# Attention window mask moved from a PE score bias to a vector-engine multiply after the exponential, with a third probability buffer and a reordered score/value pipeline

A Trainium2 kernel in raw Bass, reviewed for correctness before it was run.

## The reference

~~~python
import numpy as np
import jax
import jax.numpy as jnp
def _softmax(x, axis=-1):
    return jax.nn.softmax(x, axis=axis)
def _gelu(x):
    return jax.nn.gelu(x, approximate=True)
def _silu(x):
    return jax.nn.silu(x)
def _sigmoid(x):
    return jax.nn.sigmoid(x)
def _layernorm(x, axis=-1, eps=1e-05):
    m = jnp.mean(x, axis=axis, keepdims=True)
    v = jnp.var(x, axis=axis, keepdims=True)
    return (x - m) / jnp.sqrt(v + eps)
def _scatter_add(tgt, idx, src, axis=0):
    return tgt.at[idx].add(src)
def _segment_sum(src, seg, n):
    return jax.ops.segment_sum(src, seg, n)
kernel_name = 'mk_adaln_d1_jaxref_r8_a389e4'
def setup_inputs(seed: int=0):
    np.random.seed(seed)
    _w = jnp.asarray
    def _L0_attn_setup():
        import jax, jax.numpy as jnp
        import numpy as np
        N_HEADS = 16
        WINDOW = 32
        def _sliding_window_bias(seq_len: int) -> jnp.ndarray:
            i = jnp.arange(seq_len)[:, None]
            j = jnp.arange(seq_len)[None, :]
            allowed = jnp.abs(i - j) <= WINDOW
            return jnp.where(allowed, 0.0, -jnp.inf).astype(jnp.float32)
        key = jax.random.key(seed)
        ks = jax.random.split(key, 6)
        B, S, D = (2, 256, 128)
        std = 0.02
        x = jax.random.normal(ks[0], (B, S, D), dtype=jnp.float32)
        wq = jax.random.normal(ks[1], (D, D), dtype=jnp.float32) * std
        wk = jax.random.normal(ks[2], (D, D), dtype=jnp.float32) * std
        wv = jax.random.normal(ks[3], (D, D), dtype=jnp.float32) * std
        wo = jax.random.normal(ks[4], (D, D), dtype=jnp.float32) * std
        bq = jnp.zeros((D,), jnp.float32)
        bk = jnp.zeros((D,), jnp.float32)
        bv = jnp.zeros((D,), jnp.float32)
        bo = jnp.zeros((D,), jnp.float32)
        return {'x': x, 'wq': wq, 'bq': bq, 'wk': wk, 'bk': bk, 'wv': wv, 'bv': bv, 'wo': wo, 'bo': bo}
    _L0_attn_in = _L0_attn_setup()
    def _L0_ffn_setup():
        import jax, jax.numpy as jnp
        import numpy as np
        DIM = 128
        HIDDEN = 128
        NUM_EXPERTS = 8
        TOP_K = 2
        key = jax.random.key(seed)
        ks = jax.random.split(key, 8)
        std = 0.02
        x = jax.random.normal(ks[0], (2, 128, DIM), dtype=jnp.float32)
        gate_w = jax.random.normal(ks[1], (NUM_EXPERTS, DIM), dtype=jnp.float32) * std
        w1 = jax.random.normal(ks[2], (NUM_EXPERTS, DIM, HIDDEN), dtype=jnp.float32) * std
        w2 = jax.random.normal(ks[3], (NUM_EXPERTS, HIDDEN, DIM), dtype=jnp.float32) * std
        w3 = jax.random.normal(ks[4], (NUM_EXPERTS, DIM, HIDDEN), dtype=jnp.float32) * std
        w1s = jax.random.normal(ks[5], (1, DIM, HIDDEN), dtype=jnp.float32) * std
        w2s = jax.random.normal(ks[6], (1, HIDDEN, DIM), dtype=jnp.float32) * std
        w3s = jax.random.normal(ks[7], (1, DIM, HIDDEN), dtype=jnp.float32) * std
        return {'x': x, 'gate_w': gate_w, 'w1': w1, 'w2': w2, 'w3': w3, 'w1s': w1s, 'w2s': w2s, 'w3s': w3s}
    _L0_ffn_in = _L0_ffn_setup()
    _L0_c = _w((lambda *s: np.random.randn(*s).astype(np.float32) * 0.05)(16, 128))
    _L0_wmod = _w((lambda *s: np.random.randn(*s).astype(np.float32) * 0.05)(128, 6 * 128) * 128 ** (-0.5))
    _d = {'L0_attn_x': _L0_attn_in['x'], 'L0_attn_wq': _L0_attn_in['wq'], 'L0_attn_bq': _L0_attn_in['bq'], 'L0_attn_wk': _L0_attn_in['wk'], 'L0_attn_bk': _L0_attn_in['bk'], 'L0_attn_wv': _L0_attn_in['wv'], 'L0_attn_bv': _L0_attn_in['bv'], 'L0_attn_wo': _L0_attn_in['wo'], 'L0_attn_bo': _L0_attn_in['bo'], 'L0_ffn_gate_w': _L0_ffn_in['gate_w'], 'L0_ffn_w1': _L0_ffn_in['w1'], 'L0_ffn_w2': _L0_ffn_in['w2'], 'L0_ffn_w3': _L0_ffn_in['w3'], 'L0_ffn_w1s': _L0_ffn_in['w1s'], 'L0_ffn_w2s': _L0_ffn_in['w2s'], 'L0_ffn_w3s': _L0_ffn_in['w3s'], 'L0_c': _L0_c, 'L0_wmod': _L0_wmod}
    _x0 = _d['L0_attn_x']
    _d['L0_attn_x'] = jax.random.normal(jax.random.fold_in(jax.random.key(seed), 1), (16, 512, 128), dtype=_x0.dtype)
    del _x0
    return _d
def reference(L0_attn_x, L0_attn_wq, L0_attn_bq, L0_attn_wk, L0_attn_bk, L0_attn_wv, L0_attn_bv, L0_attn_wo, L0_attn_bo, L0_ffn_gate_w, L0_ffn_w1, L0_ffn_w2, L0_ffn_w3, L0_ffn_w1s, L0_ffn_w2s, L0_ffn_w3s, L0_c, L0_wmod):
    def _L0_attn_ref(x, wq, bq, wk, bk, wv, bv, wo, bo):
        import jax, jax.numpy as jnp
        import numpy as np
        N_HEADS = 16
        WINDOW = 32
        def _sliding_window_bias(seq_len: int) -> jnp.ndarray:
            i = jnp.arange(seq_len)[:, None]
            j = jnp.arange(seq_len)[None, :]
            allowed = jnp.abs(i - j) <= WINDOW
            return jnp.where(allowed, 0.0, -jnp.inf).astype(jnp.float32)
        B, S, D = x.shape
        H = N_HEADS
        dh = D // H
        scale = dh ** (-0.5)
        q = (x @ wq.T + bq).reshape(B, S, H, dh).transpose(0, 2, 1, 3)
        k = (x @ wk.T + bk).reshape(B, S, H, dh).transpose(0, 2, 1, 3)
        v = (x @ wv.T + bv).reshape(B, S, H, dh).transpose(0, 2, 1, 3)
        scores = jnp.einsum('bhqd,bhkd->bhqk', q, k) * scale
        scores = scores + _sliding_window_bias(S)[None, None]
        attn = jax.nn.softmax(scores, axis=-1)
        out = jnp.einsum('bhqk,bhkd->bhqd', attn, v)
        out = out.transpose(0, 2, 1, 3).reshape(B, S, D)
        return out @ wo.T + bo
    def _L0_ffn_ref(x, gate_w, w1, w2, w3, w1s, w2s, w3s):
        import jax, jax.numpy as jnp
        import numpy as np
        DIM = 128
        HIDDEN = 128
        NUM_EXPERTS = 8
        TOP_K = 2
        bs, slen, dim = x.shape
        xt = x.reshape(bs * slen, dim)
        logits = xt @ gate_w.T
        scores = jax.nn.softmax(logits.astype(jnp.float32), axis=1).astype(x.dtype)
        top_scores, sel = jax.lax.top_k(scores, TOP_K)
        sel_flat = sel.reshape(-1)
        order = jnp.argsort(sel_flat, stable=True)
        top_scores_sorted = top_scores.reshape(-1)[order]
        token_idx = order // TOP_K
        eid = sel_flat[order]
        routed_in = xt[token_idx] * top_scores_sorted[:, None]
        out_routed = jnp.zeros_like(routed_in)
        for e in range(NUM_EXPERTS):
            m = (eid == e)[:, None]
            xe = jnp.where(m, routed_in, 0.0)
            h = jax.nn.silu(xe @ w1[e]) * (xe @ w3[e])
            out_routed = out_routed + jnp.where(m, h @ w2[e], 0.0)
        hs = jax.nn.silu(xt @ w1s[0]) * (xt @ w3s[0])
        out = hs @ w2s[0]
        out = out.at[token_idx].add(out_routed)
        return out.reshape(bs, slen, dim)
    x = L0_attn_x
    mod = (_silu(L0_c) @ L0_wmod).reshape(L0_c.shape[0], 6, 1, -1)
    sa, ca, ga, sb, cb, gb = (mod[:, 0], mod[:, 1], mod[:, 2], mod[:, 3], mod[:, 4], mod[:, 5])
    ga = (2 * (ga >= 0) - 1) * jnp.maximum(jnp.abs(ga), 0.25)
    gb = (2 * (gb >= 0) - 1) * jnp.maximum(jnp.abs(gb), 0.25)
    h = _layernorm(x, axis=-1) * (1 + ca) + sa
    x = x + ga * _L0_attn_ref(h, L0_attn_wq, L0_attn_bq, L0_attn_wk, L0_attn_bk, L0_attn_wv, L0_attn_bv, L0_attn_wo, L0_attn_bo)
    h = _layernorm(x, axis=-1) * (1 + cb) + sb
    x = x + gb * _L0_ffn_ref(h, L0_ffn_gate_w, L0_ffn_w1, L0_ffn_w2, L0_ffn_w3, L0_ffn_w1s, L0_ffn_w2s, L0_ffn_w3s)
    return x
_drawn_inputs = setup_inputs
def setup_inputs(seed=0):
    import zlib
    import numpy as np
    out = dict(_drawn_inputs(seed))
    spreads = {'L0_attn_bq': (0.0, 0.8),
     'L0_attn_bk': (0.0, 0.8),
     'L0_attn_bv': (0.0, 0.8),
     'L0_attn_bo': (0.0, 0.324)}
    factors = {'L0_attn_wq': 8.0,
     'L0_attn_wk': 8.0,
     'L0_attn_wv': 8.0,
     'L0_attn_wo': 8.0,
     'L0_ffn_gate_w': 8.0,
     'L0_ffn_w1': 8.0,
     'L0_ffn_w2': 8.0,
     'L0_ffn_w3': 8.0,
     'L0_ffn_w1s': 8.0,
     'L0_ffn_w2s': 8.0,
     'L0_ffn_w3s': 8.0}
    for name, (base, spread) in spreads.items():
        noise = np.random.default_rng([zlib.crc32(name.encode()), seed]).standard_normal(out[name].shape)
        drawn = base * np.exp(spread * noise) if base else spread * noise
        out[name] = jnp.asarray(drawn.astype(out[name].dtype))
    for name, factor in factors.items():
        out[name] = (out[name] * factor).astype(out[name].dtype)
    return out
~~~

## The kernel before

This version passed the check below.

Parts that the change does not touch are left out, as marked.

~~~python
import numpy as np
import concourse.bass as bass
from concourse import mybir
from contextlib import ExitStack
F32 = mybir.dt.float32
F32R = mybir.dt.float32r
BF16 = mybir.dt.bfloat16
U32 = mybir.dt.uint32
ALU = mybir.AluOpType
ACT = mybir.ActivationFunctionType
AX = mybir.AxisListType
B, S, D = 16, 512, 128
H, DH = 16, 8
HG, HJ = 4, 4
WIN = 32
NE = 8
SCALE = DH ** -0.5
EPS = 1e-5
NEG = -1e30
QB = 128
NQB = S // QB
MB = 32
MK = MB + 2 * WIN
NMB = S // MB
PB = 64
NPB = S // PB
SP_ = S + 2 * WIN
NSC = NPB * 2
NX = NE + 1
MROW = 24
FILL = {
    "maxima": (0, 1, 2, 3),
    "sums": (4,),
    "division": (5,),
    "norm": (6,),
    "features": (7,),
    "router": (8,),
}
CSPLIT = 2
def ln_sems(sem, name):
    return {k: sem(f"{name}_{k}") for k in ("bn", "ve", "rstd", "xn", "tr", "h", "hh", "hl")}
def build(nc, x, w13, w2, wqkv, wo, gate, bias, borow, cT, wmod, out):
    ctx = ExitStack()
    with ctx:
        def sb(name, shape, dt=F32):
            return ctx.enter_context(nc.sbuf_tensor(name, shape, dt))
        def sem(name):
            return ctx.enter_context(nc.semaphore(name))
        q_scr = nc.dram_tensor("q_scr", (HJ, 4, 32, S), F32, kind="Internal").ap()
        k_scr = nc.dram_tensor("k_scr", (HJ, 4, 32, S), F32, kind="Internal").ap()
        m_scr = nc.dram_tensor("m_scr", (B, 3, D), F32, kind="Internal").ap()
        s_scr = nc.dram_tensor("s_scr", (NQB * NE, QB), F32, kind="Internal").ap()
# ... lines 53 to 70 left out
        lowrow = sb("lowrow", [128, 1])
        rsel = sb("rsel", [128, NPB, 128], F32R)
        mhalf = sb("mhalf", [128, 1])
        zero = sb("zero", [128, 1])
        spare = sb("spare", [128, 1])
        iota8 = sb("iota8", [128, NE])
        mq = sb("mq", [128, 3, MK], BF16)
        mk = sb("mk", [128, 3, PB], BF16)
        xt = sb("xt", [128, NQB, D])
        xb = sb("xb", [128, NQB, D])
        xn = sb("xn", [128, NQB, D])
        def ln_tiles(name):
            return {"st": sb(name + "_st", [128, NQB, 6]), "mv": sb(name + "_mv", [128, NQB, 2]),
                    "ve": sb(name + "_ve", [128, NQB]), "rstd": sb(name + "_rstd", [128, NQB]),
                    "xn": xn, "h": sb(name + "_h", [128, S])}
        ln1, ln2 = ln_tiles("l1"), ln_tiles("l2")
        hhp = sb("hhp", [128, SP_], F32R)
        hlp = sb("hlp", [128, SP_], F32R)
        bqs = sb("bqs", [128, 1])
        qh, ql = sb("qh", [128, S], F32R), sb("ql", [128, S], F32R)
        kh, kl = sb("kh", [128, S], F32R), sb("kl", [128, S], F32R)
        vf = sb("vf", [128, SP_])
        v = sb("v", [128, NPB, 128])
        q4 = sb("q4", [128, HG, HJ, S], F32R)
        k4 = sb("k4", [128, HG, SP_], F32R)
        mx = sb("mx", [128, HG, NMB])
        mn = sb("mn", [128, HG, NMB], F32R)
        p = sb("p", [128, 2, H * PB])
        nm = sb("nm", [128, NPB, HJ, PB])
        rdh, rdx = sb("rdh", [128, HJ * PB], F32R), sb("rdx", [128, HJ * PB], F32R)
        rden_t = sb("rden", [128, HJ * PB])
        rden = rden_t[:]
        o = sb("o", [128, HJ, S])
        yt = sb("yt", [128, NQB, D])
        x2 = sb("x2", [128, NQB, D])
        h2h = sb("h2h", [128, S], F32R)
        h2l = sb("h2l", [128, S], F32R)
        rm, dl, ex = sb("rm", [128, NQB]), sb("dl", [128, NQB, NE]), sb("ex", [128, NQB, NE])
        es, er, sc = sb("es", [128, NQB]), sb("er", [128, NQB]), sb("sc", [128, NQB, NE])
        m8 = sb("m8", [128, NQB, 8])
# ... lines 111 to 132 left out
        ps = {n: ctx.enter_context(nc.psum_tensor(f"ps_{n}", [128, 512], F32))
              for n in ("S0", "S1", "PV", "A", "B", "Y", "M0", "M1")}
        sc_ps = (ps["S0"], ps["S1"])
        mx_ps = rb_ps = (ps["S0"], ps["S1"], ps["PV"], ps["M0"])
        ab_ps = {n: (ps["A"], ps["B"]) for n in range(NX)}
        ab_ps[2] = (ps["PV"], ps["M0"])
        ab_ps[7] = (ps["S0"], ps["S1"])
        w_in = sem("w_in")
        e_in = sem("e_in")
        cst = sem("cst")
        cst_all = sem("cst_all")
        z_in = sem("z_in")
        scr0 = sem("scr0")
        s_th, s_sl, s_mod, s_wom = sem("s_th"), sem("s_sl"), sem("s_mod"), sem("s_wom")
        s_wh, s_wl, s_w2, s_bo, s_md = sem("s_wh"), sem("s_wl"), sem("s_w2"), sem("s_bo"), sem("s_md")
        s_sv, s_mr, s_mw, s_ma = sem("s_sv"), sem("s_mr"), sem("s_mw"), sem("s_ma")
        l1, l2 = ln_sems(sem, "l1"), ln_sems(sem, "l2")
        x_in = sem("x_in")
        q_mm, k_mm, v_mm = sem("q_mm"), sem("k_mm"), sem("v_mm")
        vf_mm, vf_d, wg_d = sem("vf_mm"), sem("vf_d"), sem("wg_d")
        v_ev, s_bq = sem("v_ev"), sem("s_bq")
        q_h, k_h, q_l, k_l = sem("q_h"), sem("k_h"), sem("q_l"), sem("k_l")
        q_scr_w, k_scr_w, qk_in = sem("q_scr_w"), sem("k_scr_w"), sem("qk_in")
        ms_mm, mx_rd, mn_d, m_in = sem("ms_mm"), sem("mx_rd"), sem("mn_d"), sem("m_in")
        sc_mm, exp_d, pv_mm, nm_d = sem("sc_mm"), sem("exp_d"), sem("pv_mm"), sem("nm_d")
        rden_d, rdh_d, rdx_d, rb_mm, o_d = (sem(n) for n in ("rden_d", "rdh_d", "rdx_d", "rb_mm", "o_d"))
        xb_d, f_d = sem("xb_d"), sem("f_d")
        wo_mm, x2_d, x2c_d = sem("wo_mm"), sem("x2_d"), sem("x2c_d")
        g_mm, g_dl, g_ex, g_ch, sm_d = sem("g_mm"), sem("g_dl"), sem("g_ex"), sem("g_ch"), sem("sm_d")
        smt_mm, smt_cp, s_wr = sem("smt_mm"), sem("smt_cp"), sem("s_wr")
        s_in = [sem(f"s_in{k}") for k in range(NE // 2)]
        a_mm, b_mm, t_d, u_d, th_d, w_d, g_d = (sem(n) for n in ("a_mm", "b_mm", "t_d", "u_d", "th_d", "w_d", "g_d"))
        y_mm, fin_d, out_d = sem("y_mm"), sem("fin_d"), sem("out_d")
        IDENT, PLANES = 3, 5
        NG = 11
        block = ctx.enter_context(nc.Block())
        def fill(expert, b, place, first):
# ... lines 170 to 173 left out
        def pipeline(eng, body):
            body(0, True, False)
            with eng.Fori(1, B - 1) as i:
                body(i, False, False)
            body(B - 1, False, True)
        def col(tile, k, b):
            return tile[:, k, bass.ds(b, 1)]
        @block.sync
        def _(sp):
# ... lines 183 to 187 left out
            sp.dma_start(wof, wo).then_inc(w_in, 16)
            sp.dma_start(bob, borow.to_broadcast([B, D])).then_inc(w_in, 16)
            def load_x(b):
                if not (isinstance(b, int) and b == 0):
# ... lines 192 to 217 left out
            def put_max(b):
                sp.wait_ge(mn_d, b + 1)
                for gg in range(HG):
                    sp.dma_start(q4[MROW:MROW + 1, gg].rearrange("o j s -> o (j s)").bitcast(F32),
                                 mn[:, gg, :].bitcast(F32)).then_inc(m_in, 16)
            def spread_scores(b):
                sp.wait_ge(smt_cp, b + 1)
                sp.dma_start(s_scr, smT[:]).then_inc(s_wr, 16)
                sp.wait_ge(s_wr, 16 * b + 16)
# ... lines 227 to 230 left out
                for k in range(NE // 2):
                    if k == NE // 2 - 1 and not (isinstance(b, int) and b == 0):
                        sp.wait_ge(u_d, NX * b)
                    sp.dma_start(sbc[:, 2 * k:2 * k + 2, :].rearrange("p e s -> p (e s)"),
                                 src[:, 2 * k * S:2 * k * S + 2 * S].to_broadcast([128, 2 * S])).then_inc(s_in[k], 16)
            def store(b):
                sp.wait_ge(fin_d, b + 1)
# ... lines 238 to 267 left out
        def _(pool):
            made = [0]
            def const(ins):
                made[0] += 1
                ins.then_inc(cst, 1)
                pool.wait_ge(cst, made[0])
            def keep(tile, pattern, base, cm, op=ALU.is_ge, val=NEG):
                const(nc.gpsimd.affine_select(out=tile, in_=tile, compare_op=op, fill=val, base=base,
                                              pattern=pattern, channel_multiplier=cm))
# ... lines 277 to 280 left out
            def gate_wo(b, first):
# ... lines 282 to 286 left out
                nc.gpsimd.tensor_tensor(womg[:], wom[:], mall[:, bass.ds(b, 1), 0, :].to_broadcast([128, HJ, D]),
                                        ALU.mult).then_inc(wg_d, 1)
            def add_bias(b, first):
                if first:
# ... lines 291 to 297 left out
            def low_h1(b):
                pool.wait_ge(l1["hh"], b + 1)
                nc.gpsimd.tensor_tensor(hlp[:, WIN:WIN + S], ln1["h"][:], hhp[:, WIN:WIN + S].bitcast(F32),
                                        ALU.subtract).then_inc(l1["hl"], 1)
            def low_h2(b):
                pool.wait_ge(l2["hh"], b + 1)
                nc.gpsimd.tensor_tensor(h2l[:], ln2["h"][:], h2h[:].bitcast(F32), ALU.subtract).then_inc(l2["hl"], 1)
            def finish(b):
                pool.wait_ge(f_d, b + 1)
                nc.gpsimd.tensor_tensor(yt[:], yt[:], x2c[:], ALU.add).then_inc(fin_d, 1)
            def keep_x2(b, first):
                pool.wait_ge(x2_d, 2 * b + 2)
                if not first:
                    pool.wait_ge(fin_d, b)
                nc.gpsimd.tensor_tensor(x2c[:].rearrange("p a d -> p (a d)"), x2[:].rearrange("p a d -> p (a d)"),
                                        zero[:].to_broadcast([128, S]), ALU.add).then_inc(x2c_d, 1)
            def expert(b, n, first):
                pool.wait_ge(u_d, NX * b + n + 1)
                nc.gpsimd.tensor_tensor(u[:, n % 2], t[:, n % 2], u[:, n % 2], ALU.mult).then_inc(w_d, 1)
            nc.gpsimd.memset(mhalf[:], -0.5).then_inc(out_d, 16)
            const(nc.gpsimd.memset(ident[:], 0.0))
            keep(ident[:], [[-1, 128]], 0, 1, ALU.not_equal, 1.0)
            const(nc.gpsimd.tensor_copy(identb[:], ident[:]))
            assert made[0] == IDENT
            const(nc.gpsimd.memset(g[:, 0], 1.0))
            const(nc.gpsimd.memset(g[:, 1], 0.0))
            assert made[0] == PLANES
            inverse(0, l1, ln1)
            low_h1(0)
            const(nc.gpsimd.memset(dsel[:], 0.0))
            for r in range(32 // NPB):
                keep(dsel[:, :, NPB * r:NPB * r + NPB], [[1, NPB], [-1, NPB]], 0, 0, ALU.not_equal, 1.0)
            const(nc.gpsimd.memset(rsel[:].bitcast(F32), 0.0))
            for row in (0, NPB):
                keep(rsel[:].rearrange("p k (c r) -> p k c r", c=HG), [[-1, NPB], [-32, HG], [0, 32]], -row, 1,
                     ALU.not_equal, 1.0)
            const(nc.gpsimd.memset(lowrow[:], -1.0))
            for c in range(HG):
                const(nc.gpsimd.memset(lowrow[32 * c:32 * c + NPB], 0.0))
            const(nc.gpsimd.iota(iota8[:], [[1, NE]], base=0, channel_multiplier=0,
                                 allow_small_or_imprecise_dtypes=True))
            const(nc.gpsimd.memset(mq[:], 0.0))
            const(nc.gpsimd.memset(mk[:], 0.0))
            for j in range(HJ):
                rows = mq[MB * j:MB * j + MB]
                keep(rows, [[0, 3], [1, MK]], 0, -1)
                keep(rows, [[0, 3], [-1, MK]], 2 * WIN, 1)
            keep(mk[:], [[0, 3], [-1, PB]], 0, 1)
            keep(mk[:], [[0, 3], [1, PB]], 2 * WIN, -1)
            keep(mq[:, 0, :], [[1, MK]], -WIN, 0)
            keep(mk[:, 0, :], [[0, PB]], -WIN, 1)
            keep(mq[:, 2, :], [[-1, MK]], MK - WIN - 1, 0)
            keep(mk[:, 2, :], [[0, PB]], 128 - WIN - 1, -1)
            nc.gpsimd.memset(zero[:], 0.0).then_inc(cst_all, 1)
            gate_wo(0, True)
            add_bias(0, True)
            def body(b, first, last):
                fill(expert, b, "maxima", first)
                if not last:
                    inverse(b + 1, l1, ln1)
                    low_h1(b + 1)
                fill(expert, b, "sums", first)
                fill(expert, b, "division", first)
                inverse(b, l2, ln2)
                if not last:
# ... lines 363 to 379 left out
        def _(act):
# ... lines 381 to 395 left out
            def high_h1(b, first):
                act.wait_ge(l1["h"], b + 1)
                if not first:
                    act.wait_ge(v_mm, 2 * b)
                nc.scalar.activation(hhp[:, WIN:WIN + S], ln1["h"][:], ACT.Copy).then_inc(l1["hh"], 1)
            def high_qk(b, first):
                act.wait_ge(q_mm, b + 1)
# ... lines 403 to 413 left out
            def copy_vf(b):
                act.wait_ge(vf_mm, b + 1)
                nc.scalar.activation(vf[:, WIN:WIN + S], ps["PV"][:], ACT.Copy).then_inc(vf_d, 1)
            def copy_v(b, first):
                if not first:
                    act.wait_ge(pv_mm, NPB * b)
                for half, bank in ((0, "PV"), (1, "M0")):
                    act.wait_ge(v_mm, 2 * b + half + 1)
                    nc.scalar.activation(v[:, 4 * half:4 * half + 4, :], ps[bank][:], ACT.Copy).then_inc(v_ev, 1)
            def maxima(b, first):
                act.wait_ge(mx_rd, NMB * b + NMB)
                if not first:
                    act.wait_ge(m_in, 64 * b)
                nc.scalar.activation(mn[:], mx[:], ACT.Copy, scale=-1.0).then_inc(mn_d, 1)
            def sums(b, i):
                act.wait_ge(pv_mm, NPB * b + 2 * i + 2)
                if i == 0 and not (isinstance(b, int) and b == 0):
                    act.wait_ge(o_d, NPB // 2 * b)
                nc.scalar.activation(nm[:, 2 * i:2 * i + 2], ps["PV"][:], ACT.Copy).then_inc(nm_d, 1)
            def high_rden(b):
                act.wait_ge(rden_d, b + 1)
                nc.scalar.activation(rdh[:], rden, ACT.Copy).then_inc(rdh_d, 1)
            def probabilities(b):
                for n in range(NSC):
                    blk, half = n // 2, n % 2
                    act.wait_ge(sc_mm, NSC * b + n + 1)
                    if blk >= 2:
                        act.wait_ge(pv_mm, NPB * b + blk - 1)
                    nc.scalar.activation(p[:, blk % 2, 512 * half:512 * half + 512], sc_ps[n % 2][:],
                                         ACT.Exp).then_inc(exp_d, 1)
                    if n % 4 == 1 and n > 4:
                        sums(b, n // 4 - 1)
                sums(b, NPB // 2 - 1)
            def high_h2(b, first):
                act.wait_ge(l2["h"], b + 1)
                if not first:
                    act.wait_ge(b_mm, NX * b)
                nc.scalar.activation(h2h[:], ln2["h"][:], ACT.Copy).then_inc(l2["hh"], 1)
            def router_exp(b):
                act.wait_ge(g_dl, b + 1)
                nc.scalar.activation(ex[:], dl[:], ACT.Exp).then_inc(g_ex, 1)
            def router_scores(b, first):
                act.wait_ge(smt_mm, b + 1)
                if not first:
                    act.wait_ge(s_wr, 16 * b)
                nc.scalar.activation(smT[:], ps["M1"][0:NQB * NE, 0:QB], ACT.Copy).then_inc(smt_cp, 1)
            def expert(b, n, first):
                if n == 0:
# ... lines 462 to 471 left out
                nc.scalar.activation(th[:, n % 2], t[:, n % 2], ACT.Tanh, scale=0.5).then_inc(th_d, 1)
            modulate(0, l1, ln1, 0, True)
            high_h1(0, True)
            high_qk(0, True)
            copy_vf(0)
            copy_v(0, True)
            maxima(0, True)
            def body(b, first, last):
                fill(expert, b, "maxima", first)
                probabilities(b)
                if not last:
                    modulate(b + 1, l1, ln1, 0, False)
                high_rden(b)
                if not last:
                    high_h1(b + 1, False)
                fill(expert, b, "sums", first)
                fill(expert, b, "division", first)
                if not last:
                    high_qk(b + 1, False)
                    copy_vf(b + 1)
                fill(expert, b, "norm", first)
                modulate(b, l2, ln2, 2, first)
                if not last:
                    copy_v(b + 1, False)
                fill(expert, b, "features", first)
# ... lines 497 to 508 left out
        def _(dve):
            nc.vector.memset(wom[:], 0.0).then_inc(z_in, 1)
            for pad in (slice(0, WIN), slice(WIN + S, WIN + S + WIN)):
                nc.vector.memset(k4[:, :, pad].bitcast(F32), 0.0)
                nc.vector.memset(hhp[:, pad].bitcast(F32), 0.0)
# ... lines 514 to 517 left out
            dve.wait_ge(s_th, 1)
            nc.vector.scalar_tensor_tensor(cth[:], cth[:], 1.0, ct[:], ALU.add, ALU.mult).then_inc(s_sv, 1)
            dve.wait_ge(s_sv, 1)
            nc.vector.tensor_scalar(csl[:], cth[:], 0.5, None, ALU.mult).then_inc(s_sl, 1)
            dve.wait_ge(s_wh, 1)
            nc.vector.scalar_tensor_tensor(wql[:, 0], wqf[:, 0], SCALE, wqh[:, 0].bitcast(F32), ALU.mult, ALU.subtract)
            nc.vector.tensor_scalar(bqs[:], bia[:, 0:1], SCALE, None, ALU.mult).then_inc(s_bq, 1)
            nc.vector.tensor_tensor(wql[:, 1:3], wqf[:, 1:3], wqh[:, 1:3].bitcast(F32), ALU.subtract).then_inc(s_wl, 1)
            dve.wait_ge(s_mod, 1)
# ... lines 527 to 541 left out
            def normal(b, s, ln, src, first):
# ... lines 543 to 545 left out
                for a in range(NQB):
                    nc.vector.tensor_scalar(ln["xn"][:, a], src[:, a], ln["mv"][:, a, 0:1],
                                            ln["rstd"][:, a:a + 1], ALU.subtract, ALU.mult).then_inc(s["xn"], 1)
            def low_qk(b, first):
                dve.wait_ge(q_h, b + 1)
                if first:
                    dve.wait_ge(s_bq, 1)
                else:
                    dve.wait_ge(q_scr_w, 48 * b)
                nc.vector.scalar_tensor_tensor(ql[:].rearrange("p (q n) -> p n q", n=NMB),
# ... lines 556 to 558 left out
                dve.wait_ge(k_h, b + 1)
                if not first:
                    dve.wait_ge(k_scr_w, 48 * b)
                nc.vector.scalar_tensor_tensor(kl[:], ps["S1"][:], bia[:, 1:2], kh[:].bitcast(F32),
                                               ALU.add, ALU.subtract).then_inc(k_l, 1)
            def maxima(b, first, lo, hi):
                if not first and lo == 0:
                    dve.wait_ge(mn_d, b)
                for n in range(lo, hi):
                    dve.wait_ge(ms_mm, NMB * b + n + 1)
                    nc.vector.tensor_reduce(mx[:, :, n], mx_ps[n % 4][:, 0:HG * MK].rearrange("p (g k) -> p g k", g=HG),
                                            AX.X, ALU.max).then_inc(mx_rd, 1)
            def invert_sums(b):
                dve.wait_ge(pv_mm, NPB * b + NPB)
                nc.vector.reciprocal(rden, ps["M0"][:, 0:256]).then_inc(rden_d, 1)
            def halve_rden(b):
                dve.wait_ge(rdh_d, b + 1)
                nc.vector.scalar_tensor_tensor(rdx[:], rdh[:].bitcast(F32), lowrow[:], rden,
                                               ALU.mult, ALU.add).then_inc(rdx_d, 1)
            def normalise(b, first):
                if not first:
                    dve.wait_ge(wo_mm, 2 * b)
                dve.wait_ge(nm_d, NPB // 2 * b + NPB // 2)
                for i in range(NPB // 2):
                    dve.wait_ge(rb_mm, NPB // 2 * b + i + 1)
                    nc.vector.tensor_tensor(
                        o[:, :, 2 * PB * i:2 * PB * i + 2 * PB].rearrange("p j (k q) -> p k j q", k=2),
                        nm[:, 2 * i:2 * i + 2], rb_ps[i][:].rearrange("p (k j q) -> p k j q", k=2, j=HJ),
                        ALU.mult).then_inc(o_d, 1)
            def residual(b, first):
                dve.wait_ge(xb_d, b + 1)
                if not first:
                    dve.wait_ge(x2c_d, b)
                for half, bank in ((0, "M1"), (1, "M0")):
                    a = slice(2 * half, 2 * half + 2)
                    dve.wait_ge(wo_mm, 2 * b + half + 1)
                    nc.vector.tensor_tensor(x2[:, a], ps[bank][:, 0:2 * D].rearrange("p (a d) -> p a d", a=2),
                                            xb[:, a], ALU.add).then_inc(x2_d, 1)
                    dve.wait_ge(x2_d, 2 * b + half + 1)
                    for a in range(2 * half, 2 * half + 2):
                        last = nc.vector.bn_stats(ln2["st"][:, a], x2[:, a])
                last.then_inc(l2["bn"], 1)
            def router(b, part):
                done = [part]
                def link(ins):
# ... lines 604 to 630 left out
                link(nc.vector.tensor_tensor(selb[:], sel[:, 0], sel[:, 1], ALU.add))
                nc.vector.tensor_tensor(sm[:].rearrange("p e a -> p a e"), sc[:], selb[:], ALU.mult).then_inc(g_ch, 1)
                assert done[0] + 1 == NG
            def gate_w(n, dst, bank):
                return nc.vector.tensor_tensor(dst[:, n % 2], bank[:], sbc[:, n - 1], ALU.mult)
            def combine(b, n, first):
# ... lines 637 to 640 left out
                nc.vector.scalar_tensor_tensor(g[:, n % 2], th[:, n % 2], 1.0, u[:, n % 2],
                                               ALU.add, ALU.mult).then_inc(g_d, 1)
            def expert(b, n, first):
                if n >= 1:
# ... lines 645 to 657 left out
            def finish(b):
                dve.wait_ge(y_mm, NX * b + NX)
                dve.wait_ge(out_d, 16 * b + 16)
                nc.vector.tensor_tensor(yt[:], ps["Y"][:].rearrange("p (a d) -> p a d", a=NQB),
                                        mall[:, bass.ds(b, 1), 1, :].to_broadcast([128, NQB, D]),
                                        ALU.mult).then_inc(f_d, 1)
            def split_experts():
                dve.wait_ge(s_wh, 2)
                nc.vector.tensor_tensor(w13l[:], w13f, w13h[:].bitcast(F32), ALU.subtract).then_inc(s_wl, 1)
            dve.wait_ge(x_in, 16)
            statistics(0, l1, ln1, xt)
            moments(0, l1, ln1)
            normal(0, l1, ln1, xt, True)
            nc.vector.memset(q4[:, 2:4].bitcast(F32), 0.0).then_inc(z_in, 1)
            low_qk(0, True)
            split_experts()
            dve.wait_ge(s_bo, 1)
            nc.vector.tensor_copy(mraw, ps["Y"][0:B, 0:2 * D]).then_inc(s_sv, 1)
            nc.vector.tensor_tensor(bo2, ps["Y"][0:B, 2 * D:3 * D], bob, ALU.add).then_inc(s_sv, 1)
            dve.wait_ge(s_sv, 3)
            nc.vector.tensor_scalar(mneg, mraw, -1.0, None, ALU.mult).then_inc(s_sv, 1)
            nc.vector.tensor_scalar(msgn, mraw, 0.0, 2.0, ALU.is_ge, ALU.mult).then_inc(s_sv, 1)
            dve.wait_ge(s_sv, 5)
            nc.vector.tensor_tensor(mabs, mneg, mraw, ALU.max).then_inc(s_sv, 1)
            dve.wait_ge(s_sv, 6)
            nc.vector.tensor_scalar(mneg, mabs, 0.25, None, ALU.max).then_inc(s_sv, 1)
            dve.wait_ge(s_sv, 7)
            nc.vector.scalar_tensor_tensor(mrow[:, 0:2], msgn, -1.0, mneg, ALU.add, ALU.mult).then_inc(s_sv, 1)
            dve.wait_ge(s_sv, 8)
            nc.vector.tensor_tensor(mrow[:, 2], mrow[:, 0], bo2, ALU.mult).then_inc(s_mr, 1)
            maxima(0, True, 0, NMB)
            def body(b, first, last):
                fill(expert, b, "maxima", first)
                if not last:
                    dve.wait_ge(x_in, 16 * b + 32)
                    statistics(b + 1, l1, ln1, xt)
                    moments(b + 1, l1, ln1)
                    normal(b + 1, l1, ln1, xt, False)
                invert_sums(b)
                halve_rden(b)
                fill(expert, b, "sums", first)
                normalise(b, first)
                fill(expert, b, "division", first)
                if not last:
                    low_qk(b + 1, False)
                residual(b, first)
                moments(b, l2, ln2)
                normal(b, l2, ln2, x2, first)
                fill(expert, b, "norm", first)
                fill(expert, b, "features", first)
                router(b, 0)
# ... lines 709 to 733 left out
        def _(pe):
# ... lines 735 to 748 left out
            mm(ps["Y"][0:B, 2 * D:3 * D], bia[:, 2:3].to_broadcast([128, B]), wof, start=True, stop=True)\
                .then_inc(s_bo, 1)
            def flip(b, s, ln, bank):
                for a in range(NQB):
                    pe.wait_ge(s["xn"], NQB * b + a + 1)
                    last = nc.tensor.transpose(ps[bank][:, QB * a:QB * a + QB], ln["xn"][:, a], ident[:])
                last.then_inc(s["tr"], 1)
            def project_qk(b, first):
                pe.wait_ge(l1["hl"], b + 1)
                hh, hl = hhp[:, WIN:WIN + S], hlp[:, WIN:WIN + S]
                if not first:
                    pe.wait_ge(o_d, NPB // 2 * b - 3)
                exact3(ps["S0"][:], wqh[:, 0, :], wql[:, 0, :], hh, hl).then_inc(q_mm, 1)
                if not first:
                    pe.wait_ge(o_d, NPB // 2 * b - 2)
                exact3(ps["S1"][:], wqh[:, 1, :], wql[:, 1, :], hh, hl).then_inc(k_mm, 1)
            def project_v(b):
                exact3(ps["PV"][:], wqh[:, 2, :], wql[:, 2, :], hhp[:, WIN:WIN + S],
                       hlp[:, WIN:WIN + S]).then_inc(vf_mm, 1)
            def flip_v(b):
                pe.wait_ge(vf_d, b + 1)
                if not (isinstance(b, int) and b == 0):
                    pe.wait_ge(x2_d, 2 * b)
                for half, bank in ((0, "PV"), (1, "M0")):
                    for i in range(4):
                        start = PB * (4 * half + i)
                        last = nc.tensor.transpose(ps[bank][:, 128 * i:128 * i + 128],
                                                   vf[:, start:start + 128], ident[:])
                    last.then_inc(v_mm, 1)
            def maxima(b, lo, hi):
                if lo == 0:
                    pe.wait_ge(qk_in, 96 * b + 96)
                for n in range(lo, hi):
                    edge = 0 if n == 0 else 2 if n == NMB - 1 else 1
                    if n == 2:
                        pe.wait_ge(v_ev, 2 * b + 2)
                    if n >= 4:
                        pe.wait_ge(mx_rd, NMB * b + n - 3)
                    bank = mx_ps[n % 4]
                    mm(bank[:, 0:HG * MK], identb[:], mq[:, edge, :].unsqueeze(1).to_broadcast([128, HG, MK]),
                       start=True, stop=False)
                    for gg in range(HG):
                        last = mm(bank[:, MK * gg:MK * gg + MK], heads[:, gg, n:NMB * (HJ * MB - 1) + n + 1:NMB],
                                  k4[:, gg, MB * n:MB * n + MK], start=False, stop=gg == HG - 1)
                    last.then_inc(ms_mm, 1)
            def values(b, blk):
                pe.wait_ge(exp_d, NSC * b + 2 * blk + 2)
                if blk == 0:
                    pe.wait_ge(v_ev, 2 * b + 2)
                elif blk % 2 == 0:
                    pe.wait_ge(nm_d, NPB // 2 * b + blk // 2)
                for c in range(HG):
                    r = slice(32 * c, 32 * c + 32)
                    mm(ps["PV"][r, 256 * (blk % 2):256 * (blk % 2) + 256], v[:, blk, r],
                       p[:, blk % 2, 256 * c:256 * c + 256], start=True, stop=True)
                for c in range(HG):
                    r = slice(32 * c, 32 * c + 32)
                    last = mm(ps["M0"][r, 0:256], dsel[:, blk, :], p[:, blk % 2, 256 * c:256 * c + 256],
                              start=blk == 0, stop=blk == NPB - 1)
                last.then_inc(pv_mm, 1)
            def scores(b, first):
                pe.wait_ge(m_in, 64 * b + 64)
                for blk in range(NPB):
                    edge = 0 if blk == 0 else 2 if blk == NPB - 1 else 1
                    for half in range(2):
                        n = 2 * blk + half
                        if n >= 2:
                            pe.wait_ge(exp_d, NSC * b + n - 1)
                        bank = sc_ps[n % 2]
                        mm(bank[:], identb[:], mk[:, edge, :].unsqueeze(1).to_broadcast([128, 8, PB]),
                           start=True, stop=False)
                        for a in range(2):
                            gg = 2 * half + a
                            last = mm(bank[:, 256 * a:256 * a + 256], k4[:, gg, PB * blk:PB * blk + 128],
                                      queries[:, gg, :, :, 2 * blk:2 * blk + 2].rearrange("p j q n -> p j n q"), start=False, stop=a == 1)
                        last.then_inc(sc_mm, 1)
                    if blk == 0 and not first:
                        down(b - 1, 1, False)
                    if blk >= 1:
                        values(b, blk - 1)
                values(b, NPB - 1)
            def spread_rden(b):
                pe.wait_ge(rdx_d, b + 1)
                pe.wait_ge(nm_d, NPB // 2 * b + NPB // 2)
                for i in range(NPB // 2):
                    for k in range(2):
                        dst = rb_ps[i][:, 256 * k:256 * k + 256]
                        last = mm(dst, rsel[:, 2 * i + k, :], rdx[:], start=True, stop=True)
                    last.then_inc(rb_mm, 1)
            def attn_out(b):
                pe.wait_ge(wg_d, b + 1)
                pe.wait_ge(o_d, NPB // 2 * b + NPB // 2)
                for a in range(NQB):
                    for j in range(HJ):
                        last = mm(ps["M1" if a < 2 else "M0"][:, D * (a % 2):D * (a % 2) + D],
                                  o[:, j, QB * a:QB * a + QB], womg[:, j, :], start=j == 0, stop=j == HJ - 1)
                    if a % 2 == 1:
                        last.then_inc(wo_mm, 1)
            def router(b):
                pe.wait_ge(l2["h"], b + 1)
                for a in range(NQB):
                    last = mm(ps["M1"][:, NE * a:NE * a + NE], ln2["h"][:, QB * a:QB * a + QB], gw[:],
                              start=True, stop=True)
                last.then_inc(g_mm, 1)
            def router_t(b):
# ... lines 854 to 865 left out
            def expert(b, n, first):
                e = (n - 1) % NX
                if n == 0:
                    pe.wait_ge(l2["hl"], b + 1)
                done = n - 1 if n - 1 in (2, 7) else n
                a_ps, b_ps = ab_ps[n]
                if n == 2:
                    if not (isinstance(b, int) and b == B - 1):
                        pe.wait_ge(mx_rd, NMB * b + 2 * NMB)
                elif n != 7 and (done >= 1 or not first):
                    pe.wait_ge(t_d, NX * b + done)
                exact3(a_ps[:], w13h[:, e, 0, :], w13l[:, e, 0, :], h2h[:], h2l[:]).then_inc(a_mm, 1)
                if n not in (2, 7) and (done >= 1 or not first):
                    pe.wait_ge(u_d, NX * b + done)
                exact3(b_ps[:], w13h[:, e, 1, :], w13l[:, e, 1, :], h2h[:], h2l[:]).then_inc(b_mm, 1)
                if n >= 4:
                    down(b, n - 2, first)
            pe.wait_ge(s_md, 1)
            pe.wait_ge(cst, IDENT)
            flip(0, l1, ln1, "M1")
            pe.wait_ge(s_wl, 1)
            pe.wait_ge(z_in, 2)
            project_qk(0, True)
            project_v(0)
            flip_v(0)
            pe.wait_ge(cst_all, 1)
            maxima(0, 0, NMB)
            def body(b, first, last):
                fill(expert, b, "maxima", first)
                scores(b, first)
                if not last:
                    if not first:
                        pe.wait_ge(smt_cp, b)
                    flip(b + 1, l1, ln1, "M1")
                fill(expert, b, "sums", first)
                spread_rden(b)
                fill(expert, b, "division", first)
                if not last:
                    project_qk(b + 1, False)
                attn_out(b)
                if not last:
                    project_v(b + 1)
                fill(expert, b, "norm", first)
                if not last:
                    flip_v(b + 1)
                flip(b, l2, ln2, "M1")
                fill(expert, b, "features", first)
                router(b)
# ... lines 914 to 942 left out
def kernel(**inputs):
# ... lines 944 to 962 left out
    for name, x in lay.items():
        arrays[name] = np.ascontiguousarray(x)
        args.append(nc.dram_tensor(name, x.shape, F32, kind="ExternalInput").ap())
    args.append(nc.dram_tensor("out", (B, S, D), F32, kind="ExternalOutput").ap())
# ... lines 967 to 970 left out
~~~

## The change

The window mask no longer costs TensorE one full-bank matmul per score bank. Scores now go to PSUM unmasked, ScalarE takes the exponential, and VectorE multiplies each half block in place by a 0/1 mask. The probability buffer grows to three slots so that `values` can trail the scores by two blocks and hide the extra stage. The next batch's layernorm work is interleaved with the masking, and its transpose is issued before the last `values`.

~~~diff
--- before.py
+++ after.py
@@ -35,8 +35,9 @@
     "norm": (6,),
     "features": (7,),
     "router": (8,),
 }
+NP = 3
 CSPLIT = 2
 def ln_sems(sem, name):
     return {k: sem(f"{name}_{k}") for k in ("bn", "ve", "rstd", "xn", "tr", "h", "hh", "hl")}
 def build(nc, x, w13, w2, wqkv, wo, gate, bias, borow, cT, wmod, out):
@@ -94,9 +95,9 @@
         q4 = sb("q4", [128, HG, HJ, S], F32R)
         k4 = sb("k4", [128, HG, SP_], F32R)
         mx = sb("mx", [128, HG, NMB])
         mn = sb("mn", [128, HG, NMB], F32R)
-        p = sb("p", [128, 2, H * PB])
+        p = sb("p", [128, NP, H * PB])
         nm = sb("nm", [128, NPB, HJ, PB])
         rdh, rdx = sb("rdh", [128, HJ * PB], F32R), sb("rdx", [128, HJ * PB], F32R)
         rden_t = sb("rden", [128, HJ * PB])
         rden = rden_t[:]
@@ -153,9 +154,9 @@
         v_ev, s_bq = sem("v_ev"), sem("s_bq")
         q_h, k_h, q_l, k_l = sem("q_h"), sem("k_h"), sem("q_l"), sem("k_l")
         q_scr_w, k_scr_w, qk_in = sem("q_scr_w"), sem("k_scr_w"), sem("qk_in")
         ms_mm, mx_rd, mn_d, m_in = sem("ms_mm"), sem("mx_rd"), sem("mn_d"), sem("m_in")
-        sc_mm, exp_d, pv_mm, nm_d = sem("sc_mm"), sem("exp_d"), sem("pv_mm"), sem("nm_d")
+        sc_mm, exp_d, p_d, pv_mm, nm_d = sem("sc_mm"), sem("exp_d"), sem("p_d"), sem("pv_mm"), sem("nm_d")
         rden_d, rdh_d, rdx_d, rb_mm, o_d = (sem(n) for n in ("rden_d", "rdh_d", "rdx_d", "rb_mm", "o_d"))
         xb_d, f_d = sem("xb_d"), sem("f_d")
         wo_mm, x2_d, x2c_d = sem("wo_mm"), sem("x2_d"), sem("x2c_d")
         g_mm, g_dl, g_ex, g_ch, sm_d = sem("g_mm"), sem("g_dl"), sem("g_ex"), sem("g_ch"), sem("sm_d")
@@ -336,19 +337,19 @@
                 const(nc.gpsimd.memset(lowrow[32 * c:32 * c + NPB], 0.0))
             const(nc.gpsimd.iota(iota8[:], [[1, NE]], base=0, channel_multiplier=0,
                                  allow_small_or_imprecise_dtypes=True))
             const(nc.gpsimd.memset(mq[:], 0.0))
-            const(nc.gpsimd.memset(mk[:], 0.0))
+            const(nc.gpsimd.memset(mk[:], 1.0))
             for j in range(HJ):
                 rows = mq[MB * j:MB * j + MB]
                 keep(rows, [[0, 3], [1, MK]], 0, -1)
                 keep(rows, [[0, 3], [-1, MK]], 2 * WIN, 1)
-            keep(mk[:], [[0, 3], [-1, PB]], 0, 1)
-            keep(mk[:], [[0, 3], [1, PB]], 2 * WIN, -1)
+            keep(mk[:], [[0, 3], [-1, PB]], 0, 1, val=0.0)
+            keep(mk[:], [[0, 3], [1, PB]], 2 * WIN, -1, val=0.0)
             keep(mq[:, 0, :], [[1, MK]], -WIN, 0)
-            keep(mk[:, 0, :], [[0, PB]], -WIN, 1)
+            keep(mk[:, 0, :], [[0, PB]], -WIN, 1, val=0.0)
             keep(mq[:, 2, :], [[-1, MK]], MK - WIN - 1, 0)
-            keep(mk[:, 2, :], [[0, PB]], 128 - WIN - 1, -1)
+            keep(mk[:, 2, :], [[0, PB]], 128 - WIN - 1, -1, val=0.0)
             nc.gpsimd.memset(zero[:], 0.0).then_inc(cst_all, 1)
             gate_wo(0, True)
             add_bias(0, True)
             def body(b, first, last):
@@ -436,15 +437,15 @@
             def probabilities(b):
                 for n in range(NSC):
                     blk, half = n // 2, n % 2
                     act.wait_ge(sc_mm, NSC * b + n + 1)
-                    if blk >= 2:
-                        act.wait_ge(pv_mm, NPB * b + blk - 1)
-                    nc.scalar.activation(p[:, blk % 2, 512 * half:512 * half + 512], sc_ps[n % 2][:],
+                    if blk >= NP:
+                        act.wait_ge(pv_mm, NPB * b + blk - NP + 1)
+                    nc.scalar.activation(p[:, blk % NP, 512 * half:512 * half + 512], sc_ps[n % 2][:],
                                          ACT.Exp).then_inc(exp_d, 1)
-                    if n % 4 == 1 and n > 4:
-                        sums(b, n // 4 - 1)
-                sums(b, NPB // 2 - 1)
+                    if n % 4 == 0 and n >= 8:
+                        sums(b, n // 4 - 2)
+                sums(b, NPB // 2 - 2)
             def high_h2(b, first):
                 act.wait_ge(l2["h"], b + 1)
                 if not first:
                     act.wait_ge(b_mm, NX * b)
@@ -480,8 +481,9 @@
                 fill(expert, b, "maxima", first)
                 probabilities(b)
                 if not last:
                     modulate(b + 1, l1, ln1, 0, False)
+                sums(b, NPB // 2 - 1)
                 high_rden(b)
                 if not last:
                     high_h1(b + 1, False)
                 fill(expert, b, "sums", first)
@@ -567,8 +569,16 @@
                 for n in range(lo, hi):
                     dve.wait_ge(ms_mm, NMB * b + n + 1)
                     nc.vector.tensor_reduce(mx[:, :, n], mx_ps[n % 4][:, 0:HG * MK].rearrange("p (g k) -> p g k", g=HG),
                                             AX.X, ALU.max).then_inc(mx_rd, 1)
+            def mask(b, lo, hi):
+                for blk in range(lo, hi):
+                    edge = 0 if blk == 0 else 2 if blk == NPB - 1 else 1
+                    for half in range(2):
+                        dve.wait_ge(exp_d, NSC * b + 2 * blk + half + 1)
+                        part = p[:, blk % NP, 512 * half:512 * half + 512].rearrange("p (k q) -> p k q", k=8)
+                        nc.vector.scalar_tensor_tensor(part, part, 1e30, mk[:, edge, :].unsqueeze(1)
+                                                       .to_broadcast([128, 8, PB]), ALU.min, ALU.mult).then_inc(p_d, 1)
             def invert_sums(b):
                 dve.wait_ge(pv_mm, NPB * b + NPB)
                 nc.vector.reciprocal(rden, ps["M0"][:, 0:256]).then_inc(rden_d, 1)
             def halve_rden(b):
@@ -687,13 +697,19 @@
             nc.vector.tensor_tensor(mrow[:, 2], mrow[:, 0], bo2, ALU.mult).then_inc(s_mr, 1)
             maxima(0, True, 0, NMB)
             def body(b, first, last):
                 fill(expert, b, "maxima", first)
+                mask(b, 0, 2)
                 if not last:
                     dve.wait_ge(x_in, 16 * b + 32)
                     statistics(b + 1, l1, ln1, xt)
+                mask(b, 2, 3)
+                if not last:
                     moments(b + 1, l1, ln1)
+                mask(b, 3, 5)
+                if not last:
                     normal(b + 1, l1, ln1, xt, False)
+                mask(b, 5, NPB)
                 invert_sums(b)
                 halve_rden(b)
                 fill(expert, b, "sums", first)
                 normalise(b, first)
@@ -791,42 +807,44 @@
                         last = mm(bank[:, MK * gg:MK * gg + MK], heads[:, gg, n:NMB * (HJ * MB - 1) + n + 1:NMB],
                                   k4[:, gg, MB * n:MB * n + MK], start=False, stop=gg == HG - 1)
                     last.then_inc(ms_mm, 1)
             def values(b, blk):
-                pe.wait_ge(exp_d, NSC * b + 2 * blk + 2)
+                pe.wait_ge(p_d, NSC * b + 2 * blk + 2)
                 if blk == 0:
                     pe.wait_ge(v_ev, 2 * b + 2)
                 elif blk % 2 == 0:
                     pe.wait_ge(nm_d, NPB // 2 * b + blk // 2)
                 for c in range(HG):
                     r = slice(32 * c, 32 * c + 32)
                     mm(ps["PV"][r, 256 * (blk % 2):256 * (blk % 2) + 256], v[:, blk, r],
-                       p[:, blk % 2, 256 * c:256 * c + 256], start=True, stop=True)
+                       p[:, blk % NP, 256 * c:256 * c + 256], start=True, stop=True)
                 for c in range(HG):
                     r = slice(32 * c, 32 * c + 32)
-                    last = mm(ps["M0"][r, 0:256], dsel[:, blk, :], p[:, blk % 2, 256 * c:256 * c + 256],
+                    last = mm(ps["M0"][r, 0:256], dsel[:, blk, :], p[:, blk % NP, 256 * c:256 * c + 256],
                               start=blk == 0, stop=blk == NPB - 1)
                 last.then_inc(pv_mm, 1)
-            def scores(b, first):
+            def scores(b, first, last):
                 pe.wait_ge(m_in, 64 * b + 64)
                 for blk in range(NPB):
-                    edge = 0 if blk == 0 else 2 if blk == NPB - 1 else 1
                     for half in range(2):
                         n = 2 * blk + half
                         if n >= 2:
                             pe.wait_ge(exp_d, NSC * b + n - 1)
                         bank = sc_ps[n % 2]
-                        mm(bank[:], identb[:], mk[:, edge, :].unsqueeze(1).to_broadcast([128, 8, PB]),
-                           start=True, stop=False)
                         for a in range(2):
                             gg = 2 * half + a
                             last = mm(bank[:, 256 * a:256 * a + 256], k4[:, gg, PB * blk:PB * blk + 128],
-                                      queries[:, gg, :, :, 2 * blk:2 * blk + 2].rearrange("p j q n -> p j n q"), start=False, stop=a == 1)
+                                      queries[:, gg, :, :, 2 * blk:2 * blk + 2].rearrange("p j q n -> p j n q"), start=True, stop=True)
                         last.then_inc(sc_mm, 1)
                     if blk == 0 and not first:
                         down(b - 1, 1, False)
-                    if blk >= 1:
-                        values(b, blk - 1)
+                    if blk >= 2:
+                        values(b, blk - 2)
+                values(b, NPB - 2)
+                if not last:
+                    if not first:
+                        pe.wait_ge(smt_cp, b)
+                    flip(b + 1, l1, ln1, "M1")
                 values(b, NPB - 1)
             def spread_rden(b):
                 pe.wait_ge(rdx_d, b + 1)
                 pe.wait_ge(nm_d, NPB // 2 * b + NPB // 2)
@@ -891,13 +909,9 @@
             pe.wait_ge(cst_all, 1)
             maxima(0, 0, NMB)
             def body(b, first, last):
                 fill(expert, b, "maxima", first)
-                scores(b, first)
-                if not last:
-                    if not first:
-                        pe.wait_ge(smt_cp, b)
-                    flip(b + 1, l1, ln1, "M1")
+                scores(b, first, last)
                 fill(expert, b, "sums", first)
                 spread_rden(b)
                 fill(expert, b, "division", first)
                 if not last:
~~~

## The check

The check is the build for the chip, then a run in the instruction-level simulator with its race detector on. The run must end, and the outputs must be finite and agree with the reference within bounds. The ways it can end:

A. it passes
B. a data race: two accesses to the same memory (SBUF, PSUM or DRAM) that nothing orders, a PSUM bank conflict among them
C. a semaphore race: a wait that different increments can meet, or an increment or clear that is not ordered with a wait and can change what the wait sees
D. deadlock or hang: instructions wait on each other for ever, whether the build finds the cycle, the simulator stops, or the run times out
E. NaN or inf turns up in an output or on the way
F. wrong values: finite, but they differ from the reference by more than the check allows
G. a read of memory that was never written or still holds another tile's data, or an access out of bounds
H. the build refuses the kernel: no space, an operand or instruction that the hardware rules do not allow, or a check of the builder such as low-precision accumulation
I. the chip stops the program with an error

## The review, before the run

**Slots of `p`.** ACT writes slot `blk % NP`, DVE rewrites it in place, and PE reads it.
- ACT to DVE: `dve.wait_ge(exp_d, NSC * b + 2 * blk + half + 1)`.
- DVE to PE: `pe.wait_ge(p_d, NSC * b + 2 * blk + 2)`. There are two increments per block and 16 per batch, which equals NSC, and DVE is the only producer.
- Reuse: for blk ≥ 3 ACT waits for `pv_mm` at `blk - NP + 1`, so block 3 waits for 1 and block 7 for 5. That is exactly `values(blk-3)`.
- Blocks 0 to 2 of the next batch have no such wait. ACT has already run `sums(b, 3)`, which needs all 8 `pv_mm` of the previous batch.

**Cycle hunt, one batch.**
- PE order is S0 S1 S2 V0 S3 V1 S4 V2 S5 V3 S6 V4 S7 V5 V6 flip V7.
- ACT runs `sums(0)` after n=8 and needs V1, which PE issues before S4.
- V2 needs `nm_d` 1, which is that `sums(0)`.
- ACT runs `sums(1)` after n=12 and needs V3, which precedes S6. V4 needs `sums(1)`.
- `sums(2)` follows n=15 and needs V5. V6 needs `sums(2)`.
- ACT then enters `modulate(b+1)`, which needs the flip that PE now issues before V7. ACT's `sums(3)` then needs V7. Leaving the flip after V7 would also have worked.
- On the last trip both sides skip flip and modulate.

**DVE in that loop.**
- `mask(0,2)` feeds V0 and V1, `mask(2,3)` feeds V2, and `mask(3,5)` feeds V3 and V4.
- `normal(b+1)` runs before the masks that V5 to V7 need. It depends on Pool's `inverse(b+1)`, fed by `moments(b+1)` earlier in DVE order.
- PE now depends on DVE getting past `x_in`. The load of x for b+1 needs the old x to be consumed, which happens in an earlier trip or the prologue. The sync body is not shown, but the earlier version also passed this wait before `invert_sums`.

**PSUM.**
- PV: V(2i+2) waits for `nm_d` i+1 before overwriting what `sums(i)` reads. `spread_rden` still waits for all four.
- S0/S1: score n waits for exp n-2. The last two exps are ordered before `spread_rden` through `p_d`, `rdx_d` and `nm_d`.
- M0 keeps its denominator group open across the moved flip, but the flip writes M1, a different bank. The `smt_cp` guard moved with the flip.
- Expert 2's use of PV and M0 is read by DVE before the masks, so `p_d` orders V0 after it.
- Each score bank now holds two single-matmul groups with `start=True`. The Trainium skill's PSUM page says that flag clears written bits and not data, and nothing accumulates afterwards, so the first 256 columns survive. `router` already uses this pattern.

**Mask contents.**
- `mk` starts at 1.0 and is cut to 0 ≤ p−q ≤ 64, with p ≥ 32 on the first edge and p ≤ 95 on the last. Every `mk` call passes `val=0.0`; `mq` keeps NEG.
- Score columns are (a, j, n, q), so `(k q)` with k=8 and q=64 matches.
- DVE sees finished constants transitively, through `cst_all`, PE, `sc_mm`, ACT and `exp_d`.

**Numerics.**
- The subtracted maximum covers only allowed keys, so an outside key can give exp above 1.
- Scores have a spread near 4, so differences stay well below the 88 where fp32 exp overflows. In the arithmetic alone even inf becomes 0 through min with 1e30 and the zero mask, but an inf on the way is itself outcome E of the check.
- Padding keys of `k4` are memset to zero, so their exp is finite.

**Operands.** Both SBUF inputs start at partition 0, so the quadrant hang does not apply. fp32 with a bf16 zero-step broadcast converts on load. The in-place form is already used for `cth`.

**Least trusted place: SBUF space.** `p` grows from 8 KiB to 12 KiB per partition. Visible tiles come to about 111 KiB. The hidden ones (`sbc`, `mall`, expert weights, `t`/`u`/`th`/`g`) plausibly add about 92 KiB. That total of roughly 203 KiB before the change becomes about 207 KiB against about 208 KiB usable. The estimate is loose, because setup tiles seem to be aliased and some sizes are guesses.

Chances: A 82%, B 3%, C 1%, D 4%, E 1%, F 3%, G 1%, H 5%, I 0%.

Forecast: A

## The result

The version deadlocked.

~~~text
DeadlockException: Deadlock detected!
simulate(): machine quiescent with 8 timeline(s) still parked — deadlock:
  core 0 I-1130: parked on SemWait { wait: SyncWait { sync_type: semaphore, id: 161, ant_name: Some("rdh_d"), wait_mode: sem_ge_imm, wait_value: Some(1), wait_reg: None }, receive_overhead_ns: 7 }
  core 0 I-1132: parked on DeviceAcquire { device: Engine { engine: DVE, component: WAIT_STAGE }, role: OTHER, parts: DeviceParts { mask: 65535, mode: 0 } }
  core 0 I-114: parked on SemWait { wait: SyncWait { sync_type: semaphore, id: 144, ant_name: Some("q_h"), wait_mode: sem_ge_imm, wait_value: Some(2), wait_reg: None }, receive_overhead_ns: 0 }
  core 0 I-2226: parked on SemWait { wait: SyncWait { sync_type: semaphore, id: 162, ant_name: Some("rdx_d"), wait_mode: sem_ge_imm, wait_value: Some(1), wait_reg: None }, receive_overhead_ns: 12 }
  core 0 I-345: parked on SemWait { wait: SyncWait { sync_type: semaphore, id: 125, ant_name: Some("l1_hh"), wait_mode: sem_ge_imm, wait_value: Some(2), wait_reg: None }, receive_overhead_ns: 35 }
  core 0 I-347: parked on DeviceAcquire { device: Engine { engine: Pool, component: WAIT_STAGE }, role: OTHER, parts: DeviceParts { mask: 65535, mode: 0 } }
  core 0 I-349: parked on DeviceAcquire { device: Engine { engine: Pool, component: WAIT_STAGE }, role: OTHER, parts: DeviceParts { mask: 65535, mode: 0 } }
  core 0 I-573: parked on SemWait { wait: SyncWait { sync_type: semaphore, id: 123, ant_name: Some("l1_tr"), wait_mode: sem_ge_imm, wait_value: Some(2), wait_reg: None }, receive_overhead_ns: 4 }
  The program has branches, so an instruction said to be still to come may never run.
  Core 0: ACT is stuck at I-573 (EventSemaphore, just before kernel.py:395): l1_tr (Sem123) is 1 and must be >= 2. Everything found on this core that adds to it has run; PE I-1985 (Matmult, kernel.py:770) is the last in program order.
  Core 0: DVE is stuck at I-1130 (TensorScalarPtr, kernel.py:586): rdh_d (Sem161) is 0 and must be >= 1. ACT I-578 (Activation, kernel.py:436) would add 1, but comes 3 instructions after I-573, where ACT is stuck; 2 more instructions would add to it.
  Core 0: SP is stuck at I-114 (DMACopy, kernel.py:197): q_h (Sem144) is 1 and must be >= 2. ACT I-584 (Activation, kernel.py:408) would add 1, but comes 7 instructions after I-573, where ACT is stuck; 1 more instruction would add to it.
[cut]
~~~

## The repair

A later version passed the same check. Against the failing version:

~~~diff
--- before.py
+++ after.py
@@ -826,21 +826,21 @@
                 pe.wait_ge(m_in, 64 * b + 64)
                 for blk in range(NPB):
                     for half in range(2):
                         n = 2 * blk + half
                         if n >= 2:
                             pe.wait_ge(exp_d, NSC * b + n - 1)
                         bank = sc_ps[n % 2]
                         for a in range(2):
                             gg = 2 * half + a
-                            last = mm(bank[:, 256 * a:256 * a + 256], k4[:, gg, PB * blk:PB * blk + 128],
+                            done = mm(bank[:, 256 * a:256 * a + 256], k4[:, gg, PB * blk:PB * blk + 128],
                                       queries[:, gg, :, :, 2 * blk:2 * blk + 2].rearrange("p j q n -> p j n q"), start=True, stop=True)
-                        last.then_inc(sc_mm, 1)
+                        done.then_inc(sc_mm, 1)
                     if blk == 0 and not first:
                         down(b - 1, 1, False)
                     if blk >= 2:
                         values(b, blk - 2)
                 values(b, NPB - 2)
                 if not last:
                     if not first:
                         pe.wait_ge(smt_cp, b)
                     flip(b + 1, l1, ln1, "M1")
~~~

## Why

**The fault.** A parameter of the builder function is overwritten before it is tested. The changed line `def scores(b, first, last):` takes the trip flag `last`. Inside its loops the same function still contains `last = mm(bank[:, 256 * a:256 * a + 256], ...)`, followed by `last.then_inc(sc_mm, 1)`. In Python these are one local variable. After the first score matmul, `last` is an instruction object, not a bool.

After the loops comes `if not last:`, with the wait on `smt_cp` and `flip(b + 1, l1, ln1, "M1")` under it. An instruction object counts as true, so the branch is not taken and the transposes are never emitted. This happens in every call: `body(0, True, False)`, the loop body, and the last trip, where skipping is right by accident. Before the change `scores` had no `last` parameter. The test stood in `body`, where `last` was still the flag.

**How the message comes about.** `flip` raises `l1["tr"]` once per call. The prologue's `flip(0, l1, ln1, "M1")` takes it to 1, and nothing else in the PE program adds to it. The tool says so: "l1_tr (Sem123) is 1 and must be >= 2. Everything found on this core that adds to it has run". The wait for 2 belongs to `modulate(b + 1, l1, ln1, 0, False)` with b = 0.

The order of code on each engine in `body(0, ...)` is as follows.
- PE: all of `scores`, up to `values(b, NPB - 1)`, then `spread_rden`, which waits for `rdx_d`. PE is parked on `rdx_d` ≥ 1, so it is already past the place where the flip should stand.
- ACT: `probabilities`, then `modulate(1, ...)`, then `sums(b, NPB // 2 - 1)`, then `high_rden`. It is stuck in `modulate`, before `high_rden`.
- DVE: the masks, `invert_sums`, then `halve_rden`, which waits for `rdh_d` from `high_rden`.

ACT therefore waits for an increment that does not exist. DVE waits for ACT, and PE waits for DVE at `rdx_d`. Pool waits for `l1_hh` ≥ 2, which `high_h1(1)` on ACT would give. SP waits for `q_h` ≥ 2, which also comes later on ACT. The root is a missing producer, not a ring of engines each holding what another needs.

**The repair.** It renames the matmul result to `done` in two lines: the assignment, and `done.then_inc(sc_mm, 1)`. `last` then keeps the caller's value and the flip is emitted for every trip but the last. This cures the cause. Those two lines are the whole printed repair, so nothing in it is unrelated. The `last` inside `values` is a local of another function and needed no change.

The repaired version passed with the mask, the three slots of `p`, the moved `sums` and the moved flip unchanged. None of those was at fault.

The emitted PE program is not shown. The skipped branch is inferred from Python's rules, and the tool's statement about the increments and the passing repair both bear it out.

## On a chip

Yes: the transposes that `flip(b + 1, l1, ln1, "M1")` should add are absent from the built program, so on a chip ACT would wait for a semaphore that nothing raises to 2, and the run would hang until its execution timeout (not run). This rests on the code and on the Trainium skill's "Debugging Trainium Hangs", which names unsatisfiable semaphore waits as one cause of kernel-level hangs.

## The review in hindsight

The review gave D 4% and forecast A. The step that went wrong is "ACT then enters `modulate(b+1)`, which needs the flip that PE now issues before V7", together with "S7 V5 V6 flip V7" in the PE order. The dependence and the place in the order were right. What was taken as given is that the flip is emitted at all: the condition `if not last:` was read by the meaning of its name, not by its value at that point.

The diff shows both halves. The new signature `def scores(b, first, last):` and the assignment `last = mm(bank[:, 256 * a:256 * a + 256], ...)` stand a few lines apart in one function. Following the value of `last` from the call to the test would have shown an instruction object there. So would counting producers of `l1["tr"]`, with the branch evaluated, against ACT's waits.

"Least trusted place: SBUF space" pointed elsewhere. The repaired version keeps the larger `p` and passed the build. The checks of slots, banks, mask and numerics named nothing that the passing run contradicts.

## What to carry to other kernels

When a change adds a parameter to a builder function, or moves a conditional block into one, look for every assignment to that name in the function before the test. Builder code that assigns an instruction to `last` and later in the same function tests a flag of that name with `if not last:` drops the guarded instructions; here the build gave no message about it. Count a semaphore's producers from the branches as Python will evaluate them, not from the text of the calls.
